# A change to a kernel

A Trainium2 kernel in Tile for eight cores. Each change is traced through the code before it is run; then its result is given, and at the end why.

## The inputs

From the reference program:

~~~python
kernel_name = 'mk_conv_attn_hybrid_d2_conv_nchw512_r2_9337fd'
~~~

The reference program's inputs, by name, type and shape, before any split over the cores:

~~~text
x: bfloat16 [4, 256, 32, 32]
L0_conv_gn_weight: bfloat16 [256]
L0_conv_gn_bias: bfloat16 [256]
L0_conv_qkv_w: bfloat16 [768, 256]
L0_conv_qkv_b: bfloat16 [768]
L0_conv_out_w: bfloat16 [256, 256]
L0_conv_out_b: bfloat16 [256]
L1_attn_qW1: bfloat16 [256, 256]
L1_attn_qW2: bfloat16 [256, 256]
L1_attn_kW1: bfloat16 [256, 256]
L1_attn_kW2: bfloat16 [256, 256]
L1_attn_vW1: bfloat16 [256, 256]
L1_attn_vW2: bfloat16 [256, 256]
L1_attn_aWq: bfloat16 [256, 256]
L1_attn_aWk: bfloat16 [256, 256]
L1_attn_aWv: bfloat16 [256, 256]
L1_attn_Wout: bfloat16 [256, 256]
L1_ffn_gate_w: bfloat16 [256, 8]
L1_ffn_w1: bfloat16 [8, 256, 1024]
L1_ffn_b1: bfloat16 [8, 1024]
L1_ffn_w2: bfloat16 [8, 1024, 256]
L1_ffn_b2: bfloat16 [8, 256]
L1_ffn_ln_g: bfloat16 [256]
L1_ffn_ln_b: bfloat16 [256]
~~~

## The kernel

This version passes the check below.

~~~python
from contextlib import ExitStack
import numpy as np
import concourse.bass as bass
import concourse.tile as tile
from concourse import mybir
from concourse.replica_groups import get_cc_xor_peer_info, get_hbm_peer
BF = mybir.dt.bfloat16
FH = mybir.dt.float16
F32 = mybir.dt.float32
AF = mybir.ActivationFunctionType
OP = mybir.AluOpType
AX = mybir.AxisListType
PE_ENG = mybir.EngineType.PE
POOL = mybir.EngineType.Pool
ACT_ENG = mybir.EngineType.Activation
DVE_ENG = mybir.EngineType.DVE
SP_ENG = mybir.EngineType.SP
def input_shard_spec():
    return {"x": (("core_a", "core_b"), None, None, None)}
def kernel(tc, ins, outs):
    nc = tc.nc
    out = outs[0]
    half = nc.partition_id() % 2
    const = tc.sbuf_pool(name="const", bufs=1)
    with (
        const as cp,
        tc.sbuf_pool(name="work", bufs=2) as wk,
    ):
        ps_stack = ExitStack()
        psb = ps_stack.enter_context(tc.psum_pool(name="psb", bufs=2))
        pss = ps_stack.enter_context(tc.psum_pool(name="pss", bufs=4))
        ph_stack = ExitStack()
        cc_stack = ExitStack()
        ph = ph_stack.enter_context(tc.sbuf_pool(name="phase1", bufs=1))
        every = cp.tile([128, 2, 2, 8, 256], BF, name="every")
        q2_own = cp.tile([128, 2, 512], FH, name="q2_own")
        q2_peer = cp.tile([128, 2, 512], FH, name="q2_peer")
        op_own = cp.tile([128, 4, 256], FH, name="op_own")
        op_peer = cp.tile([128, 4, 256], FH, name="op_peer")
        ALL = {PE_ENG, ACT_ENG, DVE_ENG, POOL}
        ch = lambda a: slice(a * 128, (a + 1) * 128)
        x_sb = ph.tile([128, 2, 1024], BF, name="x_sb")
        xv = ins["x"][:, :, :, :].rearrange("b (c p) h w -> p (b c) (h w)", p=128)
        nc.sync.dma_start(out=x_sb[:, 0, :], in_=xv[:, 0, :])
        nc.scalar.dma_start(out=x_sb[:, 1, :], in_=xv[:, 1, :])
        gm = np.kron(np.eye(16, dtype=np.float16), np.full((8, 8), 0.125, np.float16))
        ca = np.concatenate([np.eye(128, dtype=np.float16), gm, np.tile(np.arange(8, dtype=np.float16), (128, 1))], 1)
        ca_d = nc.inline_tensor(ca, name="ca_d")
        consta = cp.tile([128, 264], FH, name="consta")
        nc.scalar.dma_start(out=consta[:], in_=ca_d[:, :])
        id_h = consta[:, 0:128]
        vec = cp.tile([128, 128], BF, name="vec")
        nc.vector.memset(vec[:], 0.0)
        vecb = cp.tile([128, 128], BF, name="vecb")
        nc.vector.memset(vecb[:], 0.0)
        dz = cp.tile([128, 512], BF, name="dz")
        nc.vector.memset(dz[:], 0.0)
        ldq = ExitStack()
        ldq.enter_context(tc.manual_schedule(engines={POOL, SP_ENG}))
        row = lambda k: ins[k][:].rearrange("(a p) -> a p", p=128)
        nc.gpsimd.dma_start(out=vec[0:2, :], in_=row("L0_conv_gn_weight"))
        nc.gpsimd.dma_start(out=vec[2:4, :], in_=row("L0_conv_gn_bias"))
        nc.gpsimd.dma_start(out=vec[4:10, :], in_=row("L0_conv_qkv_b"))
        qkvw = ph.tile([128, 6, 256], BF, name="qkvw")
        nc.sync.dma_start(out=qkvw[:], in_=ins["L0_conv_qkv_w"][:, :].rearrange("(a p) c -> p a c", p=128))
        nc.gpsimd.dma_start(out=vecb[10:12, :], in_=row("L1_ffn_ln_g"))
        nc.gpsimd.dma_start(out=vecb[12:14, :], in_=row("L1_ffn_ln_b"))
        ob_row = cp.tile([1, 256], BF, name="ob_row")
        nc.gpsimd.dma_start(out=ob_row[:], in_=ins["L0_conv_out_b"][:].rearrange("(o c) -> o c", o=1))
        wo = ph.tile([128, 2, 256], BF, name="wo")
        mat = lambda k: ins[k][:, :].rearrange("(a p) c -> p a c", p=128)
        nc.sync.dma_start(out=wo[:], in_=mat("L0_conv_out_w"))
        x_own = ph.tile([128, 2, 512], BF, name="x_own")
        for z in range(2):
            nc.sync.dma_start(out=x_own[:, :, z * 256:(z + 1) * 256], in_=xv[:, :, bass.ds(half * 256 + z * 512, 256)])
        W = {}
        for k in ["aWq", "aWk", "qW2", "aWv", "Wout", "vW2", "qW1", "kW1", "vW1", "kW2"]:
            W[k] = ph.tile([128, 2, 256], BF, name="w_" + k)
            nc.sync.dma_start(out=W[k][:], in_=mat("L1_attn_" + k))
        gate = cp.tile([128, 2, 8], BF, name="gate")
        nc.sync.dma_start(out=gate[:], in_=mat("L1_ffn_gate_w"))
        cb = np.concatenate([np.triu(np.ones((128, 128), np.float16)), np.tile(np.arange(1, 1025, dtype=np.float16), (128, 1))], 1)
        cb_d = nc.inline_tensor(cb, name="cb_d")
        constb = cp.tile([128, 1152], FH, name="constb")
        nc.sync.dma_start(out=vecb[16:32, :], in_=ins["L1_ffn_b2"][:, :].rearrange("e (a p) -> (e a) p", p=128))
        nc.sync.dma_start(out=vecb[32:96, :], in_=ins["L1_ffn_b1"][:, :].rearrange("e (a p) -> (e a) p", p=128))
        nc.sync.dma_start(out=constb[:], in_=cb_d[:, :])
        tri = constb[:, 0:128]
        iota = constb[:, 128:1152]
        w1 = cp.tile([128, 8, 2, 1024], BF, name="w1")
        w2 = cp.tile([128, 8, 8, 256], BF, name="w2")
        for e in range(8):
            nc.sync.dma_start(out=w1[:, e], in_=ins["L1_ffn_w1"][e].rearrange("(a p) f -> p a f", p=128))
            nc.sync.dma_start(out=w2[:, e], in_=ins["L1_ffn_w2"][e].rearrange("(a p) f -> p a f", p=128))
        ldq.close()
        one_b = cp.tile([1, 1], BF, name="one_b")
        nc.gpsimd.memset(one_b[:], 1.0)
        one_h = cp.tile([128, 128], FH, name="one_h")
        nc.gpsimd.memset(one_h[:], 1.0)
        nh4 = cp.tile([128, 2, 2], F32, name="nh4")
        nc.gpsimd.memset(nh4[:], -0.5)
        nhalf = cp.tile([128, 2], F32, name="nhalf")
        nc.gpsimd.memset(nhalf[:], -0.5)
        cc = cc_stack.enter_context(tc.collective(
            replica_groups=[list(range(8))],
            shared_outs=[q2_peer[:], op_peer[:], every[:]],
            sems=11,
        ))
        def to_peer(dst, src, sem):
            for arm in tc.SwitchCoreId([POOL]):
                pi = get_hbm_peer(arm.pa)
                cc.remote_dma(dst, src, remote_sem=cc.sems[sem], pid=pi.peer_pid, routing_id=pi.peer_routing_id, dma_engine_mask=pi.peer_dma_mask)
        def evict(eng, o, i):
            if eng == "v":
                nc.vector.tensor_copy(out=o, in_=i)
            else:
                nc.scalar.copy(out=o, in_=i)
        def warm(n, cols=512):
            p = pss.tile([128, 512], F32, name="warm", tag="s")
            for _ in range(n):
                nc.tensor.matmul(p[:, 0:cols], dz[:, 0:128], dz[:, 0:cols], start=True, stop=True)
        def transpose_mat(src, name, eng="v"):
            dst = ph.tile([128, 2, 256], BF, name=name)
            p = pss.tile([128, 2, 256], BF, name="tp", tag="s")
            for a in range(2):
                for b in range(2):
                    nc.tensor.transpose(p[:, b, ch(a)], src[:, a, ch(b)], id_b[:])
            evict(eng, dst[:], p[:])
            return dst
        def mm256(lhs, rhs, name, eng="a", dt=FH):
            dst = ph.tile([128, 2, 256], dt, name=name)
            p = pss.tile([128, 2, 256], F32, name="mp", tag="s")
            for a in range(2):
                for k in range(2):
                    nc.tensor.matmul(p[:, a, :], lhs(k, a), rhs(k), start=(k == 0), stop=(k == 1))
            evict(eng, dst[:], p[:])
            return dst
        man = ExitStack()
        man.enter_context(tc.manual_schedule(engines=ALL))
        warm(8)
        mv = cp.tile([128, 2, 2], F32, name="mv")
        bst = cp.tile([128, 2, 6], F32, name="bst")
        dz1 = cp.tile([128, 1], F32, name="dz1")
        nc.vector.memset(dz1[:], 0.0)
        junk = ph.tile([128, 1024], FH, name="junk")
        s2 = cp.tile([128, 2], F32, name="s2")
        nc.scalar.activation(dz1[:], dz1[:], AF.Exp)
        nc.scalar.activation(junk[:, 0:512], x_sb[:, 1, 0:512], AF.Identity, accum_out=s2[:, 0:1])
        nc.scalar.activation(junk[:, 0:512], x_sb[:, 1, 0:512], AF.Square, accum_out=s2[:, 1:2])
        mw = cp.tile([128, 2], F32, name="mw")
        bsw = cp.tile([128, 6], F32, name="bsw")
        id_b = cp.tile([128, 128], BF, name="id_b")
        grp = cp.tile([128, 128], F32, name="grp")
        e_iota = cp.tile([128, 8], F32, name="e_iota")
        for h in range(2):
            nc.vector.bn_stats(out=bst[:, h, :], in_=x_sb[:, 0, h * 512:(h + 1) * 512])
        nc.vector.bn_aggr(out=mv[:, 0, :], in_=bst[:].rearrange("p a b -> p (a b)"))
        nc.vector.bn_stats(out=bsw[:], in_=x_sb[:, 1, 512:1024])
        nc.vector.scalar_tensor_tensor(out=mv[:, 0, 1:2], in0=mv[:, 0, 0:1], scalar=mv[:, 0, 0:1], in1=mv[:, 0, 1:2], op0=OP.mult, op1=OP.add)
        nc.vector.bn_aggr(out=mw[:], in_=bsw[:])
        nc.vector.tensor_copy(out=grp[:], in_=consta[:, 128:256])
        nc.vector.scalar_tensor_tensor(out=mw[:, 1:2], in0=mw[:, 0:1], scalar=mw[:, 0:1], in1=mw[:, 1:2], op0=OP.mult, op1=OP.add)
        nc.vector.tensor_scalar(out=mv[:, 1, :], in0=s2[:], scalar1=1.0 / 1024, scalar2=None, op0=OP.mult)
        nc.vector.scalar_tensor_tensor(out=mv[:, 1, :], in0=mw[:], scalar=0.5, in1=mv[:, 1, :], op0=OP.mult, op1=OP.add)
        nc.gpsimd.tensor_copy(out=id_b[:], in_=id_h[:])
        nc.gpsimd.tensor_copy(out=e_iota[:], in_=consta[:, 256:264])
        M = mm256(lambda k, a: qkvw[:, k, ch(a)], lambda k: qkvw[:, 2 + k, :], "M", "a")
        vp = pss.tile([128, 128], BF, name="vp", tag="s")
        nc.tensor.transpose(vp[:], vec[:], id_b[:])
        vT = cp.tile([128, 16], F32, name="vT")
        vTb = cp.tile([128, 16], BF, name="vTb")
        gp = pss.tile([128, 2, 2], F32, name="gp", tag="s")
        nc.tensor.matmul(gp[:].rearrange("p a b -> p (a b)"), grp[:], mv[:].rearrange("p a b -> p (a b)"), start=True, stop=True)
        warm(3)
        gs = cp.tile([128, 2, 2], F32, name="gs")
        gv = cp.tile([128, 2], F32, name="gv")
        nc.vector.tensor_copy(out=gs[:], in_=gp[:])
        nc.vector.tensor_tensor(out=gv[:], in0=gs[:, :, 0], in1=gs[:, :, 0], op=OP.mult)
        nc.vector.scalar_tensor_tensor(out=gv[:], in0=gs[:, :, 1], scalar=1e-5, in1=gv[:], op0=OP.add, op1=OP.subtract)
        nc.gpsimd.tensor_tensor(out=gv[:], in0=gv[:], in1=nhalf[:], op=OP.pow)
        nc.vector.tensor_copy(out=vT[:], in_=vp[:, 0:16])
        nc.vector.tensor_copy(out=vTb[:], in_=vp[:, 0:16])
        wkb_p = pss.tile([128, 2], F32, name="wkb_p", tag="s")
        for a in range(2):
            for k in range(2):
                nc.tensor.matmul(wkb_p[:, a:a + 1], qkvw[:, 2 + k, ch(a)], vTb[:, 4 + k:5 + k], start=(k == 0), stop=(k == 1))
        wkb = cp.tile([128, 2], F32, name="wkb")
        nc.scalar.mul(wkb[:], wkb_p[:], 0.0625)
        gsc = cp.tile([128, 2], F32, name="gsc")
        gbi = cp.tile([128, 2], F32, name="gbi")
        nc.vector.tensor_tensor(out=gsc[:], in0=gv[:], in1=vT[:, 0:2], op=OP.mult)
        nc.vector.tensor_tensor(out=gbi[:], in0=gs[:, :, 0], in1=gsc[:], op=OP.mult)
        nc.vector.tensor_tensor(out=gbi[:], in0=vT[:, 2:4], in1=gbi[:], op=OP.subtract)
        xn = ph.tile([128, 2, 1024], FH, name="xn")
        xo = ph.tile([128, 2, 512], FH, name="xo")
        for c in range(2):
            nc.vector.tensor_scalar(out=xo[:, c, :], in0=x_own[:, c, :], scalar1=gsc[:, c:c + 1], scalar2=gbi[:, c:c + 1], op0=OP.mult, op1=OP.add)
        for c in range(2):
            nc.vector.tensor_scalar(out=xn[:, c, :], in0=x_sb[:, c, :], scalar1=gsc[:, c:c + 1], scalar2=gbi[:, c:c + 1], op0=OP.mult, op1=OP.add)
        woT = transpose_mat(wo, "woT", "a")
        warm(2)
        WVO = mm256(lambda k, a: qkvw[:, 4 + k, ch(a)], lambda k: woT[:, k, :], "WVO", "a")
        qm = ph.tile([128, 2, 512], FH, name="qm")
        for a in range(2):
            p = pss.tile([128, 512], F32, name="qp", tag="s")
            for k in range(2):
                nc.tensor.matmul(p[:], M[:, k, ch(a)], xo[:, k, :], start=(k == 0), stop=(k == 1))
            nc.scalar.activation(qm[:, a, :], p[:], AF.Identity, bias=wkb[:, a:a + 1], scale=0.0625)
        aqT = transpose_mat(W["aWq"], "aqT", "a")
        V = ph.tile([128, 8, 256], FH, name="V")
        def Vmm(j, eng):
            p = pss.tile([128, 2, 256], F32, name="vpp", tag="s")
            for i in range(2):
                for k in range(2):
                    nc.tensor.matmul(p[:, i, :], xn[:, k, ch(2 * j + i)], WVO[:, k, :], start=(k == 0), stop=(k == 1))
            evict(eng, V[:, 2 * j:2 * j + 2, :], p[:])
        xT = ph.tile([128, 4, 256], F32, name="xT")
        xTh = ph.tile([128, 4, 256], FH, name="xTh")
        ob = ph.tile([128, 256], F32, name="ob")
        obr = ph.tile([1, 256], FH, name="obr")
        def ob_row_mm():
            p = pss.tile([1, 256], F32, name="ob_p", tag="s")
            for k in range(2):
                nc.tensor.matmul(p[:], vTb[:, 8 + k:9 + k], woT[:, k, :], start=(k == 0), stop=False)
            nc.tensor.matmul(p[:], one_b[:], ob_row[:], start=False, stop=True)
            nc.scalar.copy(out=obr[:], in_=p[:])
        def ob_mm():
            p = pss.tile([128, 256], F32, name="obb", tag="s")
            nc.tensor.matmul(p[:], one_h[0:1, :], obr[:], start=True, stop=True)
            nc.scalar.copy(out=ob[:], in_=p[:])
        def xT_mm():
            p = pss.tile([128, 4, 256], FH, name="xtp", tag="s")
            for i in range(4):
                for c in range(2):
                    nc.tensor.transpose(p[:, i, ch(c)], xo[:, c, ch(i)], id_h[:])
            nc.scalar.copy(out=xTh[:], in_=p[:])
            for i in range(4):
                nc.gpsimd.tensor_tensor(out=xT[:, i, :], in0=xTh[:, i, :], in1=ob[:], op=OP.add)
        t = ph.tile([128, 4, 256], F32, name="t")
        Ps, Zs, PTs, ms = {}, {}, {}, {}
        def S(i):
            sp = psb.tile([128, 1024], F32, name="sp", tag="b")
            for h in range(2):
                for k in range(2):
                    nc.tensor.matmul(sp[:, h * 512:(h + 1) * 512], qm[:, k, ch(i)], xn[:, k, h * 512:(h + 1) * 512], start=(k == 0), stop=(k == 1))
            nm = wk.tile([128, 1], F32, name="nm")
            nc.vector.tensor_reduce(out=nm[:], in_=sp[:], axis=AX.X, op=OP.max, negate=True)
            Ps[i] = (sp, nm)
        def E(i):
            sp, nm = Ps[i]
            P = ph.tile([128, 1024], FH, name="P", bufs=3)
            Z = wk.tile([128, 1], F32, name="Z", bufs=4)
            nc.scalar.activation(P[:], sp[:], AF.Exp, bias=nm[:], accum_out=Z[:])
            Ps[i], Zs[i] = P, Z
        def T(i):
            p = pss.tile([128, 8, 128], FH, name="ptp", tag="s")
            PT = ph.tile([128, 8, 128], FH, name="PT", bufs=2)
            for j in range(8):
                nc.tensor.transpose(p[:, j, :], Ps[i][:, ch(j)], id_h[:])
            nc.vector.tensor_copy(out=PT[:, 0:4], in_=p[:, 0:4])
            nc.scalar.copy(out=PT[:, 4:8], in_=p[:, 4:8])
            PTs[i] = PT
        def O(i):
            op = pss.tile([128, 256], F32, name="op", tag="s")
            for j in range(8):
                nc.tensor.matmul(op[:], PTs[i][:, j, :], V[:, j, :], start=(j == 0), stop=(j == 7))
            rz = wk.tile([128, 1], F32, name="rz")
            nc.vector.reciprocal(out=rz[:], in_=Zs[i][:])
            nc.vector.scalar_tensor_tensor(out=t[:, i, :], in0=op[:], scalar=rz[:], in1=xT[:, i, :], op0=OP.mult, op1=OP.add)
            s6 = wk.tile([128, 6], F32, name="s6a")
            m2 = wk.tile([128, 2], F32, name="m2a", bufs=4)
            nc.vector.bn_stats(out=s6[:], in_=t[:, i, :])
            nc.vector.bn_aggr(out=m2[:], in_=s6[:])
            r = wk.tile([128, 1], F32, name="ra", bufs=4)
            nc.vector.tensor_scalar(out=r[:], in0=m2[:, 1:2], scalar1=1e-5, scalar2=None, op0=OP.add)
            nc.gpsimd.tensor_tensor(out=r[:], in0=r[:], in1=nhalf[:, 0:1], op=OP.pow)
            ms[i] = (m2, r)
        xl = ph.tile([128, 2, 512], FH, name="xl")
        xts = {}
        def L(i):
            m2, r = ms[i]
            xt = wk.tile([128, 256], FH, name="xt")
            nc.vector.tensor_scalar(out=xt[:], in0=t[:, i, :], scalar1=m2[:, 0:1], scalar2=r[:], op0=OP.subtract, op1=OP.mult)
            xts[i] = xt
        def X(i):
            xp = pss.tile([128, 2, 128], FH, name="xp", tag="s")
            for c in range(2):
                nc.tensor.transpose(xp[:, c, :], xts[i][:, ch(c)], id_h[:])
            nc.scalar.copy(out=xl[:, :, ch(i)], in_=xp[:])
        W1h = {}
        for k in ("qW1", "kW1", "vW1"):
            W1h[k] = ph.tile([128, 2, 256], BF, name="h_" + k)
            nc.gpsimd.tensor_scalar(out=W1h[k][:], in0=W[k][:], scalar1=0.5, scalar2=None, op0=OP.mult)
        S(0)
        ob_row_mm()
        akT = transpose_mat(W["aWk"], "akT", "a")
        E(0)
        Vmm(0, "v")
        S(1)
        ob_mm()
        E(1)
        xT_mm()
        Vmm(1, "v")
        Vmm(2, "v")
        T(0)
        S(2)
        Vmm(3, "a")
        E(2)
        R = mm256(lambda k, a: aqT[:, k, ch(a)], lambda k: akT[:, k, :], "R")
        O(0)
        T(1)
        S(3)
        E(3)
        q2T = transpose_mat(W["qW2"], "q2T", "a")
        avT = transpose_mat(W["aWv"], "avT", "a")
        L(0)
        O(1)
        X(0)
        T(2)
        QR = mm256(lambda k, a: q2T[:, k, ch(a)], lambda k: R[:, k, :], "QR")
        AO = mm256(lambda k, a: avT[:, k, ch(a)], lambda k: W["Wout"][:, k, :], "AO")
        L(1)
        O(2)
        X(1)
        T(3)
        v2T = transpose_mat(W["vW2"], "v2T", "a")
        vbp = pss.tile([128, 128], BF, name="vbp", tag="s")
        nc.tensor.transpose(vbp[:], vecb[:], id_b[:])
        vTB = cp.tile([128, 128], F32, name="vTB")
        nc.scalar.copy(out=vTB[:], in_=vbp[:])
        gatef = cp.tile([128, 2, 8], FH, name="gatef")
        for c in range(2):
            nc.gpsimd.tensor_scalar(out=gatef[:, c, :], in0=gate[:, c, :], scalar1=vTB[:, 10 + c:11 + c], scalar2=None, op0=OP.mult)
        bb = cp.tile([128, 2, 128], BF, name="bb")
        for c in range(2):
            nc.gpsimd.tensor_copy(out=bb[:, c, :], in_=vTB[:, 12 + c:13 + c].to_broadcast([128, 128]))
        L(2)
        O(3)
        X(2)
        hs = {k: ph.tile([128, 2, 512], FH, name="hh_" + k) for k in ("qW1", "kW1", "vW1")}
        def silu_mm(k, h):
            sl = slice(h * 256, (h + 1) * 256)
            p = pss.tile([128, 2, 256], F32, name="hp", tag="s")
            for a in range(2):
                for c in range(2):
                    nc.tensor.matmul(p[:, a, :], W1h[k][:, c, ch(a)], xl[:, c, sl], start=(c == 0), stop=(c == 1))
            th = ph.tile([128, 2, 256], F32, name="th", bufs=2)
            nc.scalar.activation(th[:], p[:], AF.Tanh)
            nc.vector.scalar_tensor_tensor(out=hs[k][:, :, sl], in0=th[:], scalar=1.0, in1=p[:], op0=OP.add, op1=OP.mult)
        def q_mm(h):
            sl = slice(h * 256, (h + 1) * 256)
            p = pss.tile([128, 2, 256], F32, name="qqp", tag="s")
            for a in range(2):
                n = 0
                for src, wt in ((xl, R), (hs["qW1"], QR)):
                    for k in range(2):
                        nc.tensor.matmul(p[:, a, :], wt[:, k, ch(a)], src[:, k, sl], start=(n == 0), stop=(n == 3))
                        n += 1
            nc.scalar.copy(out=q2_own[:, :, sl], in_=p[:])
        k_own = ph.tile([128, 2, 512], FH, name="k_own")
        v_own = ph.tile([128, 4, 256], FH, name="v_own")
        def k_mm(h):
            sl = slice(h * 256, (h + 1) * 256)
            p = pss.tile([128, 2, 256], F32, name="kp", tag="s")
            for a in range(2):
                for k in range(2):
                    nc.tensor.matmul(p[:, a, :], W["kW2"][:, k, ch(a)], hs["kW1"][:, k, sl], start=(k == 0), stop=(k == 1))
            nc.vector.tensor_tensor(out=k_own[:, :, sl], in0=p[:], in1=xl[:, :, sl], op=OP.add)
        def v_mm():
            p = ps2.tile([128, 4, 256], F32, name="vv", tag="b")
            for i in range(4):
                n = 0
                for src, wt in ((xl, AO), (hs["vW1"], VAO)):
                    for k in range(2):
                        nc.tensor.matmul(p[:, i, :], src[:, k, ch(i)], wt[:, k, :], start=(n == 0), stop=(n == 3))
                        n += 1
            nc.vector.tensor_copy(out=v_own[:, 0:2, :], in_=p[:, 0:2, :])
            nc.scalar.copy(out=v_own[:, 2:4, :], in_=p[:, 2:4, :])
        silu_mm("qW1", 0)
        L(3)
        silu_mm("kW1", 0)
        VAO = mm256(lambda k, a: v2T[:, k, ch(a)], lambda k: AO[:, k, :], "VAO")
        X(3)
        q_mm(0)
        silu_mm("qW1", 1)
        k_mm(0)
        silu_mm("kW1", 1)
        q_mm(1)
        to_peer(q2_peer[:], q2_own[:], 0)
        silu_mm("vW1", 0)
        k_mm(1)
        silu_mm("vW1", 1)
        gc_p = pss.tile([128, 8], F32, name="gc_p", tag="s")
        for k in range(2):
            nc.tensor.matmul(gc_p[:], bb[:, k, :], gate[:, k, :], start=(k == 0), stop=(k == 1))
        gc = cp.tile([128, 8], F32, name="gc")
        nc.scalar.copy(out=gc[:], in_=gc_p[:])
        gn_p = pss.tile([128, 8], F32, name="gn_p", tag="s")
        for k in range(2):
            nc.tensor.matmul(gn_p[:], one_h[:], gatef[:, k, :], start=(k == 0), stop=(k == 1))
        gn_sum = cp.tile([128, 8], F32, name="gn_sum")
        nc.scalar.mul(gn_sum[:], gn_p[:], -1.0 / 256)
        gatec = cp.tile([128, 2, 8], FH, name="gatec")
        nc.gpsimd.tensor_tensor(out=gatec[:], in0=gatef[:], in1=gn_sum[:].rearrange("p (o e) -> p o e", o=1).to_broadcast([128, 2, 8]), op=OP.add)
        ps_stack.close()
        ps2 = ps_stack.enter_context(tc.psum_pool(name="ps2", bufs=4, reuse_waits="tile"))
        P1 = ph.tile([128, 4, 1024], FH, name="P1")
        vs = ph.tile([128, 4, 256], FH, name="vs")
        sps = {}
        def s1_own(j):
            sps[j] = ps2.tile([128, 1024], F32, name="sp1", tag="b")
            for k in range(2):
                nc.tensor.matmul(sps[j][:, 0:512], k_own[:, k, ch(j)], q2_own[:, k, :], start=(k == 0), stop=(k == 1))
        def s1_peer(j):
            p = sps[j]
            for k in range(2):
                nc.tensor.matmul(p[:, 512:1024], k_own[:, k, ch(j)], q2_peer[:, k, :], start=(k == 0), stop=(k == 1))
            nm = wk.tile([128, 1], F32, name="nm1")
            nc.vector.tensor_reduce(out=nm[:], in_=p[:], axis=AX.X, op=OP.max, negate=True)
            Z = wk.tile([128, 1], F32, name="Z1", bufs=4)
            nc.scalar.activation(P1[:, j, :], p[:], AF.Exp, bias=nm[:], accum_out=Z[:])
            return Z
        def vscale(j, Z):
            nc.vector.reciprocal(out=Z[:], in_=Z[:])
            nc.vector.tensor_scalar(out=vs[:, j, :], in0=v_own[:, j, :], scalar1=Z[:], scalar2=None, op0=OP.mult)
        og = {}
        def oj(w, j):
            if j == 0 and w == 0:
                for i in range(2):
                    og[0, i] = ps2.tile([128, 2, 256], F32, name="og0", tag="b")
                    if i == 0:
                        for _ in range(3):
                            nc.tensor.matmul(og[0, 0][:], dz[:, 0:128], dz[:], start=True, stop=True)
            if j == 0 and w == 1:
                og[1] = ps2.tile([128, 4, 256], F32, name="og1", tag="b")
            for i in range(4):
                q = 512 * (1 - w) + i * 128
                o = og[1][:, i, :] if w else og[0, i // 2][:, i % 2, :]
                nc.tensor.matmul(o, P1[:, j, q:q + 128], vs[:, j, :], start=(j == 0 and i % 2 == 0), stop=(w == 0 and j == 3), skip_group_check=True)
        s1_own(0)
        cc.wait_inc(cc.sems[0], 16, acquire=[q2_peer[:]])
        z0 = s1_peer(0)
        s1_own(1)
        z1 = s1_peer(1)
        s1_own(2)
        z2 = s1_peer(2)
        v_mm()
        vscale(0, z0)
        s1_own(3)
        z3 = s1_peer(3)
        oj(0, 0)
        vscale(1, z1)
        oj(1, 0)
        oj(0, 1)
        vscale(2, z2)
        oj(0, 2)
        vscale(3, z3)
        oj(0, 3)
        for i in range(2):
            h = slice(2 * i, 2 * i + 2)
            evict("v", op_own[:, 2 * i, :], og[0, i][:, 0, :])
            evict("a", op_own[:, 2 * i + 1, :], og[0, i][:, 1, :])
            to_peer(op_peer[:, h, :], op_own[:, h, :], 1 + i)
        for j in range(1, 4):
            oj(1, j)
        un = cp.tile([128, 4, 256], FH, name="un")
        th2 = cp.tile([128, 4, 256], FH, name="th2")
        nb = cp.tile([128, 4], F32, name="nb")
        t2 = cp.tile([128, 4, 256], F32, name="t2")
        s6b = cp.tile([128, 4, 6], F32, name="s6b")
        m2b = cp.tile([128, 4, 2], F32, name="m2b")
        rb = cp.tile([128, 4, 2], F32, name="rb")
        res = cp.tile([128, 4, 256], FH, name="res")
        l = cp.tile([128, 4, 8], F32, name="l")
        m8 = cp.tile([128, 4, 8], F32, name="m8")
        mi = cp.tile([128, 4, 8], mybir.dt.uint32, name="mi")
        eq = cp.tile([128, 4, 2, 8], FH, name="eq")
        sel = cp.tile([128, 4, 8], FH, name="sel")
        lp = {}
        def ID(pr):
            for i in (2 * pr, 2 * pr + 1):
                nc.tensor.matmul(og[1][:, i, :], id_h[:], op_peer[:, i, :], start=False, stop=True, skip_group_check=True)
        def A(pr):
            cs = (2 * pr, 2 * pr + 1)
            for q, i in enumerate(cs):
                nc.vector.tensor_tensor(out=t2[:, i, :], in0=og[1][:, i, :], in1=t[:, i, :], op=OP.add)
            ps = slice(2 * pr, 2 * pr + 2)
            for i in cs:
                nc.scalar.copy(out=th2[:, i, :], in_=t2[:, i, :])
            for i in cs:
                nc.vector.bn_stats(out=s6b[:, i, :], in_=t2[:, i, :])
            for i in cs:
                nc.vector.bn_aggr(out=m2b[:, i, :], in_=s6b[:, i, :])
            nc.vector.tensor_scalar(out=rb[:, ps, 0], in0=m2b[:, ps, 1], scalar1=1.0 + 1e-5, scalar2=1e-10, op0=OP.mult, op1=OP.add)
            nc.gpsimd.tensor_tensor(out=rb[:, ps, 0], in0=rb[:, ps, 0], in1=nhalf[:], op=OP.pow)
        xu = cp.tile([128, 4, 2, 128], FH, name="xu")
        def U(pr):
            xp = ps2.tile([128, 2, 2, 128], FH, name="xp2", tag="b")
            for q in range(2):
                for c in range(2):
                    nc.tensor.transpose(xp[:, q, c, :], th2[:, 2 * pr + q, ch(c)], id_h[:])
            nc.scalar.copy(out=xu[:, 2 * pr:2 * pr + 2], in_=xp[:])
        def G(pr):
            lp[pr] = ps2.tile([128, 2, 8], F32, name="lp", tag="b")
            for q in range(2):
                for k in range(2):
                    nc.tensor.matmul(lp[pr][:, q, :], xu[:, 2 * pr + q, k, :], gatec[:, k, :], start=(k == 0), stop=(k == 1))
        def N(pr):
            ps = slice(2 * pr, 2 * pr + 2)
            nc.vector.scalar_tensor_tensor(out=nb[:, ps], in0=m2b[:, ps, 0], scalar=-1.0, in1=rb[:, ps, 0], op0=OP.mult, op1=OP.mult)
            for i in (2 * pr, 2 * pr + 1):
                nc.scalar.activation(un[:, i, :], t2[:, i, :], AF.Identity, scale=rb[:, i, 0:1], bias=nb[:, i:i + 1])
        ex = cp.tile([128, 4, 8], F32, name="ex")
        ew = cp.tile([128, 2, 4], F32, name="ew")
        b48 = lambda ap: ap.to_broadcast([128, 4, 8])
        def gate_w1():
            nc.vector.tensor_tensor(out=ex[:], in0=l[:], in1=b48(m8[:, :, 0:1]), op=OP.subtract)
            nc.vector.tensor_tensor(out=ew[:, 1, :], in0=m8[:, :, 1], in1=m8[:, :, 0], op=OP.subtract)
            nc.scalar.activation(ex[:], ex[:], AF.Exp)
            nc.scalar.activation(ew[:, 1, :], ew[:, 1, :], AF.Exp)
            nc.scalar.activation(dz1[:], dz1[:], AF.Gelu)
        def RT(pr):
            cs = (2 * pr, 2 * pr + 1)
            ps = slice(2 * pr, 2 * pr + 2)
            nc.vector.tensor_tensor(out=l[:, ps, :], in0=lp[pr][:], in1=rb[:, ps, 0:1].to_broadcast([128, 2, 8]), op=OP.mult)
            nc.vector.tensor_tensor(out=l[:, ps, :], in0=l[:, ps, :], in1=gc[:].rearrange("p (o e) -> p o e", o=1).to_broadcast([128, 2, 8]), op=OP.add)
            for i in cs:
                nc.vector.max(out=m8[:, i, :], in_=l[:, i, :])
            for i in cs:
                nc.vector.max_index(out=mi[:, i, :], in_max=m8[:, i, :], in_values=l[:, i, :])
            for k in range(2):
                nc.vector.tensor_tensor(out=eq[:, ps, k, :], in0=e_iota[:].rearrange("p (o e) -> p o e", o=1).to_broadcast([128, 2, 8]), in1=mi[:, ps, k:k + 1].to_broadcast([128, 2, 8]), op=OP.is_equal)
            nc.vector.tensor_tensor(out=sel[:, ps, :], in0=eq[:, ps, 0, :], in1=eq[:, ps, 1, :], op=OP.add)
        cc.wait_inc(cc.sems[1], 16, acquire=[op_peer[:, 0:2, :]])
        ID(0)
        A(0)
        cc.wait_inc(cc.sems[2], 16, acquire=[op_peer[:, 2:4, :]])
        ID(1)
        U(0)
        G(0)
        A(1)
        U(1)
        G(1)
        N(0)
        RT(0)
        N(1)
        RT(1)
        wm = ps2.tile([128, 512], F32, name="wm", tag="b")
        for _ in range(4):
            nc.tensor.matmul(wm[:], dz[:, 0:128], dz[:], start=True, stop=True)
        ps_stack.close()
        psf = ps_stack.enter_context(tc.psum_pool(name="psf", bufs=2, reuse_waits="tile"))
        ph_stack.close()
        ffn = ph_stack.enter_context(tc.sbuf_pool(name="ffn", bufs=1, reuse_waits="tile"))
        rkp = psf.tile([128, 5, 8], F32, name="rkp", tag="x")
        ybuf = ffn.tile([128, 2, 1536], BF, name="ybuf")
        ytmps = []
        for b in range(2):
            yt = ffn.tile([128, 2, 512], BF, name="ytmp%d" % b)
            nc.gpsimd.memset(yt[:], 0.0)
            ytmps.append(yt)
        for i in (4, 0, 1, 2, 3):
            for j in range(min(i + 1, 4)):
                nc.tensor.matmul(rkp[:, i, :], tri[:] if j == i else one_h[:], sel[:, j, :], start=(j == 0), stop=(j == min(i, 3)))
        cnt_i = cp.tile([1, 8], mybir.dt.int32, name="cnt_i")
        nc.vector.tensor_scalar(out=cnt_i[:], in0=rkp[0:1, 4, :], scalar1=1.0, scalar2=None, op0=OP.max)
        gate_w1()
        rk = cp.tile([128, 4, 8], F32, name="rk")
        nc.vector.tensor_tensor(out=rk[:], in0=rkp[:, 0:4, :], in1=sel[:], op=OP.mult)
        reg = {}
        _, counts = nc.values_load_multi_w_load_instructions(
            cnt_i[:], engines=(DVE_ENG, PE_ENG, ACT_ENG), min_val=1, max_val=512,
            skip_runtime_bounds_check_because="an expert's count is clamped to 1 and its tokens are at most 512",
        )
        for k, en in (("dve", nc.vector), ("pe", nc.tensor), ("act", nc.scalar)):
            for g in range(2):
                rs = [en.shape_register(4 * g + q) for q in range(4)]
                en.move_shape(rs, [[(1, counts[4 * g + q]), (1, 1), (1, 1), (1, 1)] for q in range(4)])
                for q in range(4):
                    reg[k, 4 * g + q] = rs[q]
        Zg = cp.tile([128, 4], F32, name="Zg")
        wh = cp.tile([128, 2, 4], F32, name="wh")
        def gate_w2():
            nc.vector.memset(ew[:, 0, :], 1.0)
            nc.vector.tensor_reduce(out=Zg[:], in_=ex[:], axis=AX.X, op=OP.add)
            nc.vector.reciprocal(out=Zg[:], in_=Zg[:])
            nc.vector.tensor_tensor(out=wh[:], in0=ew[:], in1=Zg[:].rearrange("p (o i) -> p o i", o=1).to_broadcast([128, 2, 4]), op=OP.mult)
        st = cp.tile([128, 8], F32, name="st")
        st2 = cp.tile([128, 8], F32, name="st2")
        st_i = cp.tile([1, 8], mybir.dt.int32, name="st_i")
        gsl = cp.tile([128, 4, 8], F32, name="gsl")
        AB = cp.tile([128, 2, 4], F32, name="AB")
        gtm = cp.tile([128, 2, 4, 8], F32, name="gtm")
        svs = []
        def starts():
            nc.vector.memset(st[:, 0:1], 0.0)
            nc.vector.tensor_copy(out=st[:, 1:8], in_=rkp[:, 4, 0:7])
            for d, x0, x1 in ((1, st, st2), (2, st2, st), (4, st, st2)):
                nc.vector.tensor_copy(out=x1[:, 0:d], in_=x0[:, 0:d])
                nc.vector.tensor_tensor(out=x1[:, d:8], in0=x0[:, d:8], in1=x0[:, 0:8 - d], op=OP.add)
            nc.vector.tensor_copy(out=st_i[:], in_=st2[0:1, :])
            _, sv = nc.values_load_multi_w_load_instructions(
                st_i[:], engines=(POOL, DVE_ENG), min_val=0, max_val=1024,
                skip_runtime_bounds_check_because="the experts' slots are 1024 in all",
            )
            svs.extend(sv)
            nc.vector.tensor_tensor(out=gsl[:], in0=rkp[:, 0:4, :], in1=b48(st2[:].rearrange("p (o e) -> p o e", o=1)), op=OP.add)
            for k in range(2):
                nc.vector.tensor_tensor(out=gtm[:, k], in0=gsl[:], in1=eq[:, :, k, :], op=OP.mult)
            nc.vector.tensor_reduce(out=AB[:].rearrange("p k i -> p (k i)"), in_=gtm[:].rearrange("p k i e -> p (k i) e"), axis=AX.X, op=OP.add)
        Pes, xss, hs2, xps = {}, {}, {}, {}
        def onehot(e):
            dve = reg["dve", e]
            Pe = ffn.tile([128, 4, 512], BF, name="Pe", bufs=3)
            for i in range(4):
                nc.vector.tensor_scalar(out=Pe[:, i, :].shape_from_register(dve), in0=iota[:, 0:512].shape_from_register(dve), scalar1=rk[:, i, e:e + 1], scalar2=None, op0=OP.is_equal)
            Pes[e] = Pe
        def dispatch(e, tag="x"):
            pe = reg["pe", e]
            for c in range(2):
                xsp = psf.tile([128, 512], F32, name="xsp", tag=tag)
                for i in range(4):
                    nc.tensor.matmul(xsp[:].shape_from_register(pe), un[:, i, ch(c)], Pes[e][:, i, :].shape_from_register(pe), start=(i == 0), stop=(i == 3))
                xps[e, c] = xsp
        def xs_evict(e, engs="va"):
            xs = ffn.tile([128, 2, 512], BF, name="xs", bufs=3)
            for c in range(2):
                r = reg[{"v": "dve", "a": "act"}[engs[c]], e]
                o, i = xs[:, c, :].shape_from_register(r), xps[e, c][:].shape_from_register(r)
                if engs[c] == "v":
                    nc.vector.tensor_scalar(out=o, in0=i, scalar1=vTB[:, 10 + c:11 + c], scalar2=vTB[:, 12 + c:13 + c], op0=OP.mult, op1=OP.add)
                else:
                    nc.scalar.activation(o, i, AF.Identity, scale=vTB[:, 10 + c:11 + c], bias=vTB[:, 12 + c:13 + c])
            xss[e] = xs
        def up(e, f):
            pe, act = reg["pe", e], reg["act", e]
            if f == 0:
                hs2[e] = ffn.tile([128, 8, 512], BF, name="h", bufs=2)
            p = psf.tile([128, 512], F32, name="hpp", tag="h", bufs=3)
            for k in range(2):
                nc.tensor.matmul(p[:].shape_from_register(pe), w1[:, e, k, ch(f)], xss[e][:, k, :].shape_from_register(pe), start=(k == 0), stop=(k == 1))
            nc.scalar.activation(hs2[e][:, f, :].shape_from_register(act), p[:].shape_from_register(act), AF.Gelu, bias=vTB[:, 32 + e * 8 + f:33 + e * 8 + f])
        yps = {}
        def down(e, c, f):
            pe = reg["pe", e]
            if f == 0:
                yps[e, c] = psf.tile([128, 512], F32, name="yp", tag="y")
            nc.tensor.matmul(yps[e, c][:].shape_from_register(pe), w2[:, e, f, ch(c)], hs2[e][:, f, :].shape_from_register(pe), start=(f == 0), stop=(f == 7))
        def y_out(e, c):
            dve, last = reg["dve", e], e == 7
            if last and c:
                act = reg["act", e]
                nc.scalar.activation(ytmps[1][:, 1, :].shape_from_register(act), yps[7, 1][:].shape_from_register(act), AF.Identity, bias=vTB[:, 31:32])
                return
            nc.vector.tensor_scalar(out=ytmps[e % 2][:, c, :].shape_from_register(dve), in0=yps[e, c][:].shape_from_register(dve), scalar1=vTB[:, 16 + 2 * e + c:17 + 2 * e + c], scalar2=None, op0=OP.add)
            if last:
                nc.vector.tensor_copy(out=ybuf[:, c, bass.ds(svs[e], 512)], in_=ytmps[e % 2][:, c, :])
            elif c:
                nc.gpsimd.tensor_copy(out=ybuf[:, :, bass.ds(svs[e], 512)], in_=ytmps[e % 2][:])
        PAB = ffn.tile([128, 2, 2, 1024], FH, name="PAB")
        PS = ffn.tile([128, 4, 1024], FH, name="PS")
        PT = ffn.tile([128, 8, 512], FH, name="PTs")
        def slot_mats(i):
            for k in range(2):
                nc.vector.tensor_scalar(out=PAB[:, k, i % 2, :], in0=iota[:], scalar1=AB[:, k, i:i + 1], scalar2=wh[:, k, i:i + 1], op0=OP.is_equal, op1=OP.mult)
            nc.vector.tensor_tensor(out=PS[:, i, :], in0=PAB[:, 0, i % 2, :], in1=PAB[:, 1, i % 2, :], op=OP.add)
        def slot_T(b):
            p = psf.tile([128, 512], FH, name="ptp2", tag="fin", bufs=1)
            for i in range(4):
                nc.tensor.transpose(p[:, ch(i)], PS[:, i, ch(b)], id_h[:])
            evict("va"[b % 2], PT[:, b, :], p[:])
        def residual(i):
            if i == 0:
                nc.vector.tensor_scalar(out=rb[:, :, 1], in0=m2b[:, :, 1], scalar1=1e-5, scalar2=None, op0=OP.add)
                nc.gpsimd.tensor_tensor(out=rb[:, :, 1], in0=rb[:, :, 1], in1=nh4[:].rearrange("p a b -> p (a b)"), op=OP.pow)
            rr = wk.tile([128, 2], F32, name="rr")
            nc.gpsimd.tensor_tensor(out=rr[:, 0:1], in0=m2b[:, i, 0:1], in1=rb[:, i, 1:2], op=OP.mult)
            nc.gpsimd.tensor_scalar(out=rr[:, 1:2], in0=rb[:, i, 1:2], scalar1=1.0, scalar2=None, op0=OP.add)
            nc.gpsimd.tensor_scalar(out=res[:, i, :], in0=t2[:, i, :], scalar1=rr[:, 1:2], scalar2=rr[:, 0:1], op0=OP.mult, op1=OP.subtract)
        onehot(0)
        dispatch(0)
        onehot(1)
        dispatch(1, "y")
        xs_evict(0, "av")
        xs_evict(1, "vv")
        onehot(2)
        for f in range(3):
            up(0, f)
        dispatch(2)
        xs_evict(2, "vv")
        for f in range(3, 8):
            up(0, f)
        starts()
        onehot(3)
        gate_w2()
        for e in range(7):
            for f in range(8):
                up(e + 1, f)
                if e and e + 2 < 8:
                    if f == 1:
                        dispatch(e + 2)
                    if f == 3:
                        xs_evict(e + 2)
                        if e + 3 < 8:
                            onehot(e + 3)
                if f >= 2:
                    for c in range(2):
                        down(e, c, f - 2)
                if f in (2, 5) and e >= 4:
                    slot_T(3 * (e - 4) + (f == 5))
            for f in range(6, 8):
                for c in range(2):
                    down(e, c, f)
            for c in range(2):
                y_out(e, c)
            if e < 4:
                slot_mats(e)
                residual(e)
            if e in (4, 5):
                slot_T(3 * (e - 4) + 2)
        for c in range(2):
            for f in range(8):
                down(7, c, f)
            y_out(7, c)
        ysl = ffn.tile([128, 2, 8, 128], BF, name="ysl")
        def y_T(c, engs):
            for b in range(2):
                p = psf.tile([128, 4, 128], BF, name="ytp", tag="h", bufs=3)
                for q in range(4):
                    nc.tensor.transpose(p[:, q, :], ybuf[:, c, ch(4 * b + q)], id_b[:])
                evict(engs[b], ysl[:, c, 4 * b:4 * b + 4, :], p[:])
        fin = {}
        def fin_res(c, h):
            fin[c, h] = psf.tile([128, 256], F32, name="fin", tag=("fin", "x", "x", "y")[2 * c + h], bufs=(1, 2, 2, 2)[2 * c + h])
            for i in range(2):
                nc.tensor.matmul(fin[c, h][:, ch(i)], res[:, 2 * h + i, ch(c)], id_h[:], start=(i == 0), stop=False, skip_group_check=True)
        def fin_mm(c, h):
            for b in range(8):
                nc.tensor.matmul(fin[c, h][:], ysl[:, c, b, :], PT[:, b, h * 256:(h + 1) * 256], start=False, stop=(b == 7), skip_group_check=True)
        ov = out[:, :, :, :].rearrange("b (c p) h w -> p b c (h w)", p=128)
        def near(arm, q):
            return get_cc_xor_peer_info(arm.logical - arm.logical % 8 + q, q, node_id_4=arm.node_id_4).peer_dma_mask.bit_count() == 16
        def emit(c, h):
            evict("va"[h], every[:, c, h, 0, :], fin[c, h][:])
            for arm in tc.SwitchCoreId([POOL]):
                r = arm.logical % 8
                if r:
                    pi = get_cc_xor_peer_info(arm.logical, r, node_id_4=arm.node_id_4)
                    sem = cc.sems[3 + 4 * near(arm, r) + 2 * c + h]
                    cc.remote_dma(every[:, c, h, r, :], every[:, c, h, 0, :], remote_sem=sem, pid=pi.peer_pid, routing_id=pi.peer_routing_id, dma_engine_mask=pi.peer_dma_mask)
                else:
                    for k in (1, 0):
                        qs = [q for q in range(1, 8) if near(arm, q) == bool(k)]
                        n = sum(get_cc_xor_peer_info(arm.logical + q, q, node_id_4=arm.node_id_4).peer_dma_mask.bit_count() for q in qs)
                        cc.wait_inc(cc.sems[3 + 4 * k + 2 * c + h], n, acquire=[every[:, c, h, q, :] for q in qs])
        y_T(0, "vv")
        nc.vector.tensor_copy(out=ybuf[:, 1, bass.ds(svs[7], 512)], in_=ytmps[1][:, 1, :])
        fin_res(0, 0)
        fin_res(0, 1)
        fin_res(1, 0)
        fin_mm(0, 0)
        y_T(1, "va")
        emit(0, 0)
        fin_mm(0, 1)
        emit(0, 1)
        fin_mm(1, 0)
        emit(1, 0)
        fin_res(1, 1)
        fin_mm(1, 1)
        emit(1, 1)
        man.close()
        for arm in tc.SwitchCoreId([SP_ENG]):
            if arm.logical % 8 == 0:
                for c in range(2):
                    for h in range(2):
                        for k in (True, False):
                            bs = [b for b in range(4) if near(arm, 2 * b + 1) == k]
                            n = bs[-1] - bs[0] + 1
                            qs = [q for q in range(1, 8) if near(arm, q) == k]
                            assert n == len(bs) and sorted(qs + [0] * k) == list(range(2 * bs[0], 2 * bs[0] + 2 * n))
                            o3 = ov[:, bs[0]:bs[0] + n, c, h * 512:(h + 1) * 512]
                            i3 = every[:, c, h, 2 * bs[0]:2 * bs[0] + 2 * n, :].rearrange("p (b g) f -> p b (g f)", g=2)
                            nc.sync.dma_start(out=o3, in_=i3)
        cc_stack.close()
        ph_stack.close()
        ps_stack.close()
~~~

## The check

Each version is built for the chip and then run in the instruction-level simulator with its race detector on. The run must end, and the outputs must be finite and agree with the reference within bounds. A version can fail by a data race, a semaphore race, a deadlock, NaN or inf, wrong values, a read of memory that it has not written, or a refusal by the build. The simulator fills memory that was never written with NaN and refuses most reads of bytes that still belong to an earlier tile. Tile gives a tile its slot at its first write; tiles of one tag take their slots in the order in which the code first writes them, while other ready work may be reordered; a deadlock over slots is found when the kernel is built.

## Change 1, to the kernel above

~~~diff
--- before.py
+++ after.py
@@ -552,7 +552,7 @@
         psf = ps_stack.enter_context(tc.psum_pool(name="psf", bufs=2, reuse_waits="tile"))
         ph_stack.close()
         ffn = ph_stack.enter_context(tc.sbuf_pool(name="ffn", bufs=1, reuse_waits="tile"))
-        rkp = psf.tile([128, 5, 8], F32, name="rkp", tag="x")
+        rkp = psf.tile([128, 5, 8], F32, name="rkp", tag="fin", bufs=1)
         ybuf = ffn.tile([128, 2, 1536], BF, name="ybuf")
         ytmps = []
         for b in range(2):
@@ -600,7 +600,7 @@
                 nc.vector.tensor_tensor(out=x1[:, d:8], in0=x0[:, d:8], in1=x0[:, 0:8 - d], op=OP.add)
             nc.vector.tensor_copy(out=st_i[:], in_=st2[0:1, :])
             _, sv = nc.values_load_multi_w_load_instructions(
-                st_i[:], engines=(POOL, DVE_ENG), min_val=0, max_val=1024,
+                st_i[:], engines=(POOL, DVE_ENG, ACT_ENG), min_val=0, max_val=1024,
                 skip_runtime_bounds_check_because="the experts' slots are 1024 in all",
             )
             svs.extend(sv)
@@ -645,17 +645,18 @@
             pe = reg["pe", e]
             if f == 0:
                 yps[e, c] = psf.tile([128, 512], F32, name="yp", tag="y")
-            nc.tensor.matmul(yps[e, c][:].shape_from_register(pe), w2[:, e, f, ch(c)], hs2[e][:, f, :].shape_from_register(pe), start=(f == 0), stop=(f == 7))
+                if e == 7:
+                    nc.tensor.matmul(yps[e, c][:], dz[:, 0:128], dz[:], start=True, stop=False, skip_group_check=True)
+            nc.tensor.matmul(yps[e, c][:].shape_from_register(pe), w2[:, e, f, ch(c)], hs2[e][:, f, :].shape_from_register(pe), start=(f == 0 and e < 7), stop=(f == 7), skip_group_check=e == 7)
         def y_out(e, c):
-            dve, last = reg["dve", e], e == 7
-            if last and c:
-                act = reg["act", e]
-                nc.scalar.activation(ytmps[1][:, 1, :].shape_from_register(act), yps[7, 1][:].shape_from_register(act), AF.Identity, bias=vTB[:, 31:32])
+            b2 = vTB[:, 16 + 2 * e + c:17 + 2 * e + c]
+            if e == 7:
+                nc.vector.tensor_scalar(out=ybuf[:, c, bass.ds(svs[e], 256)], in0=yps[e, c][:, 0:256], scalar1=b2, scalar2=None, op0=OP.add)
+                nc.scalar.activation(ybuf[:, c, bass.ds(svs[e] + 256, 256)], yps[e, c][:, 256:512], AF.Identity, bias=b2)
                 return
-            nc.vector.tensor_scalar(out=ytmps[e % 2][:, c, :].shape_from_register(dve), in0=yps[e, c][:].shape_from_register(dve), scalar1=vTB[:, 16 + 2 * e + c:17 + 2 * e + c], scalar2=None, op0=OP.add)
-            if last:
-                nc.vector.tensor_copy(out=ybuf[:, c, bass.ds(svs[e], 512)], in_=ytmps[e % 2][:, c, :])
-            elif c:
+            dve = reg["dve", e]
+            nc.vector.tensor_scalar(out=ytmps[e % 2][:, c, :].shape_from_register(dve), in0=yps[e, c][:].shape_from_register(dve), scalar1=b2, scalar2=None, op0=OP.add)
+            if c:
                 nc.gpsimd.tensor_copy(out=ybuf[:, :, bass.ds(svs[e], 512)], in_=ytmps[e % 2][:])
         PAB = ffn.tile([128, 2, 2, 1024], FH, name="PAB")
         PS = ffn.tile([128, 4, 1024], FH, name="PS")
@@ -668,7 +669,7 @@
             p = psf.tile([128, 512], FH, name="ptp2", tag="fin", bufs=1)
             for i in range(4):
                 nc.tensor.transpose(p[:, ch(i)], PS[:, i, ch(b)], id_h[:])
-            evict("va"[b % 2], PT[:, b, :], p[:])
+            evict("v", PT[:, b, :], p[:])
         def residual(i):
             if i == 0:
                 nc.vector.tensor_scalar(out=rb[:, :, 1], in0=m2b[:, :, 1], scalar1=1e-5, scalar2=None, op0=OP.add)
@@ -690,9 +691,10 @@
         xs_evict(2, "vv")
         for f in range(3, 8):
             up(0, f)
+        onehot(3)
         starts()
-        onehot(3)
         gate_w2()
+        sl = [(5, 2), (5, 4), (5, 6), (6, 1), (6, 3), (6, 5), (6, 7)]
         for e in range(7):
             for f in range(8):
                 up(e + 1, f)
@@ -700,28 +702,24 @@
                     if f == 1:
                         dispatch(e + 2)
                     if f == 3:
-                        xs_evict(e + 2)
+                        xs_evict(e + 2, "va" if e < 4 else "vv")
                         if e + 3 < 8:
                             onehot(e + 3)
                 if f >= 2:
                     for c in range(2):
                         down(e, c, f - 2)
-                if f in (2, 5) and e >= 4:
-                    slot_T(3 * (e - 4) + (f == 5))
+                if (e, f) in sl:
+                    slot_T(sl.index((e, f)))
             for f in range(6, 8):
                 for c in range(2):
                     down(e, c, f)
             for c in range(2):
                 y_out(e, c)
+            if 1 <= e < 5:
+                slot_mats(e - 1)
             if e < 4:
-                slot_mats(e)
                 residual(e)
-            if e in (4, 5):
-                slot_T(3 * (e - 4) + 2)
-        for c in range(2):
-            for f in range(8):
-                down(7, c, f)
-            y_out(7, c)
+        slot_T(7)
         ysl = ffn.tile([128, 2, 8, 128], BF, name="ysl")
         def y_T(c, engs):
             for b in range(2):
@@ -753,14 +751,21 @@
                         qs = [q for q in range(1, 8) if near(arm, q) == bool(k)]
                         n = sum(get_cc_xor_peer_info(arm.logical + q, q, node_id_4=arm.node_id_4).peer_dma_mask.bit_count() for q in qs)
                         cc.wait_inc(cc.sems[3 + 4 * k + 2 * c + h], n, acquire=[every[:, c, h, q, :] for q in qs])
-        y_T(0, "vv")
-        nc.vector.tensor_copy(out=ybuf[:, 1, bass.ds(svs[7], 512)], in_=ytmps[1][:, 1, :])
+        for f in range(8):
+            down(7, 0, f)
+        y_out(7, 0)
+        for f in range(4):
+            down(7, 1, f)
+        y_T(0, "va")
+        for f in range(4, 8):
+            down(7, 1, f)
+        y_out(7, 1)
         fin_res(0, 0)
         fin_res(0, 1)
         fin_res(1, 0)
         fin_mm(0, 0)
+        emit(0, 0)
         y_T(1, "va")
-        emit(0, 0)
         fin_mm(0, 1)
         emit(0, 1)
         fin_mm(1, 0)
~~~

### Trace

1. The diff, in order:
   - `rkp` moves from tag "x" to tag "fin", `bufs=1`.
   - The `st_i` load gains ACT_ENG.
   - `down(7,...)` gets a zero matmul over all 512 columns of `yps[7,c]`, then accumulates.
   - `y_out(7,c)` writes two 256-column halves straight into `ybuf`, one on DVE and one on ACT. `ytmps` serves only e = 0..6.
   - `slot_T` evicts on DVE only.
   - `onehot(3)` goes before `starts()`.
   - `sl` schedules `slot_T(0..6)`, and `slot_T(7)` follows the loop. `slot_mats(e - 1)` runs after e = 1..4.
   - `xs_evict` takes "vv" from e = 4.
   - `down(7)`, `y_T` and `emit(0,0)` are reordered, and the late `ybuf` copy is removed.

2. PSUM slots. Tags are x 2, h 3, y 2, fin 1, which makes 8 banks of 2 KiB, as before. `rkp` is 5*8*4 = 160 bytes. Its readers are `cnt_i`, `rk`, and in `starts()` the `st` and `gsl` lines. Does anything claim fin before `gsl`? The next fin tile is `ptp2` in `slot_T(0)`, at (5,2), and its transposes read `PS`, which depends on `AB`, which depends on `gsl`. So the slot is free by then. Tag x now begins with `xsp` for dispatch(0), c = 0 and 1, and dispatch(2) waits on `xs_evict(0)`, which is written earlier. No cycle is found there.

3. `onehot(3)` first. `Pe` has three slots, and Pe3 takes Pe0's, freed by dispatch(0). That dispatch is written well before and waits only on `onehot(0)` and slots. The registers `reg["dve",3]` and `rk` exist before any onehot. `svs` is first used at `y_out(0)`, after `starts()`.

4. ACT registers. `counts` already loads 8 values onto ACT, and the new `sv` adds 8 more. DVE already carries both sets plus the shape registers, so the load takes a form the kernel uses elsewhere. `ybuf` has 1536 columns. The ACT half ends at most at 1024+256+256 = 1536 and the DVE half at 1280, so both stay in bounds. `svs[e] + 256` is arithmetic on a value that now lives on ACT.

5. The zero matmul. `dz` is [128,512] BF of zeros, and the output is one full 2 KiB bank with `start=True`. The Trainium skill says that such a matmul clears the bits of the bank and then sets those of the columns it writes, and that a later matmul without that flag adds where the bit is set (PSUM page). The following eight use `start=(f == 0 and e < 7)`, which is False for e = 7, so they add to zero on the first `counts[7]` columns. Columns from the count to 511 are exactly zero. Both calls carry `skip_group_check`. Nothing is left unwritten for the reads `[:, 0:256]` and `[:, 256:512]`.

6. Two readers on one bank: DVE and ACT both read `yps[7,c]`. Is this a bank collision? Tile orders any same-bank pair of two engines within a tensor; `T(i)` splits `ptp` between the same engines. That ordering closes it.

7. Values of `ybuf`. For e = 6 the Pool copy writes `svs[6]` to +512 over both c, spilling into expert 7's range. Are the new writes ordered after it? They overlap on the same tile through run-time offsets, and Tile tracks write-after-write, so the DVE and ACT writes come after it. The two halves are disjoint. Bias: `b2` for e = 7 is columns 30 and 31, as before. Past the count each slot holds the bias alone. Total slots are 512*2 = 1024, so `svs[7]` plus the real count is 1024, and those extra columns are 1024 and above, outside `y_T`'s `ch(0..7)`. If expert 7 has no token, `svs[7]` is 1024 and everything lands outside. All of [0,1024) is covered, since every window is 512 wide and starts where the previous real count ends.

8. The removed copy carried `ytmps[1][:,1]` for e = 7 into `ybuf`. The ACT and DVE pair now write `ybuf` c = 1 before `y_T(1)`. `ytmps[1]` keeps e = 1, 3, 5, with both c written by DVE before the Pool copy. No reader of the old e = 7 staging remains.

9. `slot_mats`: e = 1,2,3,4 give i = 0,1,2,3. `PAB` index i % 2 alternates and is tracked. `wh` and `AB` come from `gate_w2` and `starts`, both before the loop. `slot_T(0)` at (5,2) needs all four `PS` rows, the last written after e = 4. `sl.index` gives 0..6 and the call after the loop gives 7, so `PT[:, 0..7]` is complete before `fin_mm`. With one fin slot, each `slot_T` waits on the previous DVE evict. Between (5,2) and (5,4) DVE holds `xs_evict(7,"vv")` at f = 3, needing dispatch(7) at f = 1, earlier on PE. No cycle.

10. The tail on PE: `down(7,0,*)`, `down(7,1,0..3)`, `y_T(0)`, `down(7,1,4..7)`. `yps[7,0]` takes the y slot of `yps[6,0]`, released by `y_out(6,0)`. `yps[7,1]` likewise takes that of `yps[6,1]`. `y_T(0)` waits on `y_out(7,0)`, which needs only `down(7,0,*)`. The h slots for `ytp` follow the last `hpp`, whose Gelu reads are earlier on ACT. `y_out(7,1)` writes c = 1 while `y_T(0)` reads c = 0; even a conservative ordering points forwards.

11. Fin tiles: `fin[0,0]` takes fin after `slot_T(7)`'s evict, `fin[0,1]` and `fin[1,0]` take x after `xs_evict(7)`, and `fin[1,1]` takes y after `yps[7,0]`. `ysl[:, 0]` is ready before `fin_mm(0,0)`. `y_T(1)` comes after `emit(0,0)` but before `fin_mm(1,0)`, the first reader of `ysl[:, 1]`.

12. `emit(0,0)` before `y_T(1)`: its Pool part may wait for peers on the receiving core, but `y_T(1)` uses only PE, DVE and ACT. The semaphores 3..10 and counts are unchanged, and each peer still sends once per (c,h).

13. The weighing. No certain fault was reached. The riskiest new access is the direct DVE and ACT write of `ybuf` at run-time offsets together with the full 512-column read of `yps[7,c]`. The zero matmul `nc.tensor.matmul(yps[e, c][:], dz[:, 0:128], dz[:], start=True, ...)` closes the unwritten columns, and Tile's tracking closes the order. What remains is how the builder treats the extra ACT registers. The forecast is a pass.

Verdict before the run: it passes the check (chance of passing: 83 in 100).

### Result

The version passed the check.

## Why change 1 passed

A near version read memory that it had not written, or went out of bounds:

~~~text
concourse.bass_interp.WorkerFailure: Worker process crashed during simulation: 1 (exit code 1), 2 (exit code 1), 3 (exit code 1), 4 (exit code 1), 5 (exit code 1), 6 (exit code 1), 7 (exit code 1), 8 (exit code 1)
Worker 1 raised RuntimeError: Attempt to read data for psum tensor yp_3227 (id: 173) accessed memory that's potentially conflicting with
- og1_1316 (line 435, id: 64)
(The other workers' errors are in this exception's `raised`, and on stderr.)
~~~

From that version to this one:

~~~diff
--- before.py
+++ after.py
@@ -646,5 +646,7 @@
             if f == 0:
                 yps[e, c] = psf.tile([128, 512], F32, name="yp", tag="y")
-            nc.tensor.matmul(yps[e, c][:].shape_from_register(pe), w2[:, e, f, ch(c)], hs2[e][:, f, :].shape_from_register(pe), start=(f == 0), stop=(f == 7))
+                if e == 7:
+                    nc.tensor.matmul(yps[e, c][:], dz[:, 0:128], dz[:], start=True, stop=False, skip_group_check=True)
+            nc.tensor.matmul(yps[e, c][:].shape_from_register(pe), w2[:, e, f, ch(c)], hs2[e][:, f, :].shape_from_register(pe), start=(f == 0 and e < 7), stop=(f == 7), skip_group_check=e == 7)
         def y_out(e, c):
             b2 = vTB[:, 16 + 2 * e + c:17 + 2 * e + c]
~~~

The riskiest place is `y_out(7, c)`. It now reads whole halves of the bank, `yps[e, c][:, 0:256]` and `yps[e, c][:, 256:512]`, while the expert matmuls write only the columns of `shape_from_register(pe)`. The old `y_out` read the same register-limited shape, so it never touched the rest.

The line that keeps this right is `nc.tensor.matmul(yps[e, c][:], dz[:, 0:128], dz[:], start=True, stop=False, skip_group_check=True)`. It writes zero to all 512 columns. The eight expert matmuls then run with `start=(f == 0 and e < 7)`, which is False for e = 7, so they add on their own columns and leave zero elsewhere. The Trainium skill states this rule in its PSUM page: a matmul without the flag adds where the bit is set.

The near version lacks exactly these lines. Its message names a read of `yp` that may conflict with `og1`, a tile of the closed `ps2` pool. Earlier tiles in that slot were also written only to a register's shape, so columns past the counts could still belong to `og1`.

The values hold as well. Past the count a slot is bias alone, and since the slots total 1024 those columns lie at 1024 and above, outside the `ch(0..7)` that `y_T` transposes.

The trace in hindsight. The forecast was right. Step 5 decided it: it found the full-width zero matmul and the False start flag, which are the lines that the near version lacks.

Step 10 is false in "which needs only `down(7,0,*)`": `y_out(7, 0)` writes `ybuf` and also follows the Pool copy of e = 6, as step 7 itself says.

Step 12 is false in "its Pool part may wait for peers on the receiving core": `cc.wait_inc` by default executes nothing and holds no engine; later accesses of the acquired parts of `every` wait for the count.

Step 3 is false in "waits only on `onehot(0)` and slots": `dispatch(0)` also reads `un`, which `N` writes, and takes its shape from `reg["pe", 0]`; both are written earlier in the code.

None of these changes the outcome. The pass settles, for this build and simulation, the doubt in step 13 about "the extra ACT registers". Step 6 rested on Tile's ordering of same-bank accesses; the run raised no conflict. A chip run is not run.

To carry over. When a PSUM read widens from a register-held shape to fixed columns, check that a write in the same tile covers every column read.
